# A change to a kernel

A Trainium2 kernel in raw Bass. Each change is traced through the code before it is run; then its result is given, and at the end why.

## The inputs

From the reference program:

~~~python
kernel_name = 'mk_seq_postln_d2_jaxref_r8_3eb1c5'
~~~

The reference program's inputs, by name, type and shape:

~~~text
L0_attn_x: float32 [16, 256, 128]
L0_attn_norm_scale: float32 [128]
L0_attn_wq: float32 [128, 16, 64]
L0_attn_wk: float32 [128, 16, 64]
L0_attn_wv: float32 [128, 16, 64]
L0_attn_w_out: float32 [16, 64, 128]
L0_attn_b_out: float32 [128]
L0_ffn_router_w: float32 [128, 8]
L0_ffn_router_b: float32 [8]
L0_ffn_sw1: float32 [128, 256]
L0_ffn_sb1: float32 [256]
L0_ffn_sw2: float32 [256, 128]
L0_ffn_sb2: float32 [128]
L0_ffn_rw1: float32 [8, 128, 256]
L0_ffn_rb1: float32 [8, 256]
L0_ffn_rw2: float32 [8, 256, 128]
L0_ffn_rb2: float32 [8, 128]
L1_attn_Wqkv: float32 [384, 128]
L1_attn_Wproj: float32 [128, 128]
L1_attn_bproj: float32 [128]
L1_ffn_router_w: float32 [8, 128]
L1_ffn_w1: float32 [8, 512, 128]
L1_ffn_w2: float32 [8, 128, 512]
~~~

## The kernel

This version passes the check below. Parts that the changes do not touch are left out, as marked.

~~~python
import concourse.bass as bass
from concourse import mybir
from contextlib import ExitStack
F32 = mybir.dt.float32
ALU = mybir.AluOpType
ACT = mybir.ActivationFunctionType
AX = mybir.AxisListType
P = 128
ROWS, S, D = 16, 256, 128
NT = S // P
H, DH = 16, 64
HP = H // 2
E = 8
HID0, HID1 = 256, 512
M0, M1 = HID0 // P, HID1 // P
# ... lines 16 to 80 stand in the diff
def count_units(it):
    seen = {k: 0 for k in BANKS}
    for units in [PRE] + [pe_units(i) for i in range(it)]:
        for _, bank in units:
            seen[bank] += 1
    return seen
class Iteration:
    def __init__(self, it, step, banks):
        self.it, self.step, self.banks = it, step, banks
        self.a, self.b, self.c = it < ROWS, 1 <= it <= ROWS, 2 <= it <= ROWS + 1
        self.next = it < ROWS - 1
        seen, self.nth = count_units(it), {}
        self.per = {k: 0 for k in BANKS}
        for name, bank in pe_units(it):
# ... lines 95 to 97 left out
    def at(self, lag, per, k):
        return (self.it - lag) * per + k + self.step * per
    def fill(self, name, before=0):
        bank, n = self.nth[name]
        return self.banks[bank][1], n - before + self.step * self.per[bank]
    def drain(self, name, before=0):
        bank, n = self.nth[name]
        return self.banks[bank][2], n - before + self.step * self.per[bank]
    def bank(self, name):
        return self.banks[self.nth[name][0]][0]
class Before(Iteration):
    def __init__(self, banks):
        self.it, self.step, self.banks = -1, 0, banks
        self.a = self.b = self.c = False
        self.next = True
        self.nth, self.per = {"HT": ("A0", 1)}, {k: 0 for k in BANKS}
def transformer_blocks(nc, x_in, norm_scale, wq_in, wk_in, wv_in, wo_in, b_out_in,
# ... lines 115 to 117 left out
    with ctx:
        def sb(name, *shape):
            return ctx.enter_context(nc.sbuf_tensor(name, list(shape), F32))
        def sem(name):
            return ctx.enter_context(nc.semaphore(name))
        wq, wk, wv = (sb(n, P, H * DH) for n in ("wq", "wk", "wv"))
        wo = sb("wo", P, HP, D)
        nscale = sb("nscale", P, 1)
        b_out = sb("b_out", P, 1, D)
        bproj = sb("bproj", P, 1, D)
        router0 = sb("router0", P, E)
        router0_b = sb("router0_b", P, 1, E)
        router1 = sb("router1", P, E)
        up0 = sb("up0", P, E + 1, HID0)
        up0_b = sb("up0_b", P, E + 1, M0)
        down0 = sb("down0", P, E + 1, M0, D)
        down0_b = sb("down0_b", E + 1, D)
        wqkv1 = sb("wqkv1", P, 3 * D)
        wproj = sb("wproj", P, D)
        up1 = sb("up1", P, E, HID1)
        down1 = sb("down1", P, E, M1, D)
        ident = sb("ident", P, P)
        minus_half, ln_eps, rms_eps, one_over_d = (sb(n, P, NT) for n in ("minus_half", "ln_eps", "rms_eps", "one_over_d"))
        x_row = sb("x_row", P, NT, D)
        x_plus = sb("x_plus", P, NT, D)
        squares = sb("squares", P, NT, D)
        sum_sq = sb("sum_sq", P, NT)
        mean_sq = sb("mean_sq", P, NT)
        rms_inv = sb("rms_inv", P, NT)
        h_row = sb("h_row", P, NT, D)
        hT = sb("hT", P, S)
# ... lines 149 to 155 stand in the diff
        oT = sb("oT", P, HP, S)
        y1 = sb("y1", P, NT, D)
        x1 = sb("x1", P, NT, D)
        x1T = sb("x1T", P, S)
        hid0 = sb("hid0", P, E + 1, M0, S)
        y2 = sb("y2", P, NT, D)
        x2 = sb("x2", P, NT, D)
# ... lines 163 to 173 stand in the diff
        aoT = sb("aoT", P, S)
        y3 = sb("y3", P, NT, D)
        x3 = sb("x3", P, NT, D)
        x3T = sb("x3T", P, S)
        hid1 = sb("hid1", P, E, M1, S)
        y4 = sb("y4", P, NT, D)
        x4 = sb("x4", P, NT, D)
        logits = [sb(f"logits{i}", P, NT, E) for i in range(2)]
        top8 = [sb(f"top8_{i}", P, NT, 8) for i in range(2)]
        top2 = [sb(f"top2_{i}", P, NT, 8) for i in range(2)]
        marked = [sb(f"marked{i}", P, NT, E) for i in range(2)]
        shifted = [sb(f"shifted{i}", P, NT, E) for i in range(2)]
        rexp = [sb(f"rexp{i}", P, NT, E) for i in range(2)]
        rsum = [sb(f"rsum{i}", P, NT) for i in range(2)]
        gates = [sb(f"gates{i}", P, NT, E + 1) for i in range(2)]
        gates0T = sb("gates0T", E + 1, S)
# ... lines 190 to 193 left out
        banks = {}
        for n in BANKS:
            t = ctx.enter_context(nc.psum_tensor(f"bank_{n}", [P, 512], F32))
            banks[n] = (t, sem(f"filled_{n}"), sem(f"drained_{n}"))
        w_loaded = sem("w_loaded")
        consts_ready = sem("consts_ready")
        wq_scaled = sem("wq_scaled")
        x_loaded = sem("x_loaded")
        sq_ready = sem("sq_ready")
        rms_ready = sem("rms_ready")
        h_ready = sem("h_ready")
        xplus_ready = sem("xplus_ready")
        max_ready = sem("max_ready")
        stats_ready = [sem(f"stats_ready{i}") for i in range(4)]
        std_ready = [sem(f"std_ready{i}") for i in range(4)]
        ln_ready = [sem(f"ln_ready{i}") for i in range(4)]
        shifted_ready = [sem(f"shifted_ready{i}") for i in range(2)]
        rexp_ready = [sem(f"rexp_ready{i}") for i in range(2)]
        gates_ready = sem("gates_ready")
# ... lines 213 to 218 stand in the diff
        def run(eng, body, before=None):
            if before:
                before(Before(banks))
            for it in range(FIRST):
                body(Iteration(it, 0, banks))
            with eng.Fori(0, LAST - FIRST + 1) as step:
                body(Iteration(FIRST, step, banks))
            for it in range(LAST + 1, ROWS + 2):
# ... lines 227 to 232 stand in the diff
        def _(sp):
            def load(dst, src):
                sp.dma_start(dst, src).then_inc(w_loaded, 16)
                n_loads[0] += 16
            def load_x(row):
                sp.dma_start(x_row[:], x_in[row, :, :].rearrange("(t p) d -> p t d", p=P)).then_inc(x_loaded, 16)
            def replicate(src, n):
                return bass.AP(src.tensor, src.offset, [[0, P], [1, n]])
            load_x(0)
            sp.dma_start(nscale[:], norm_scale.rearrange("(p a) -> p a", a=1)).then_inc(stored, 16)
            for dst, src in ((wv, wv_in), (wq, wq_in), (wk, wk_in)):
                load(dst[:], src.rearrange("d h e -> d (h e)"))
            load(wo[:], wo_in.rearrange("h e d -> (h e) d").rearrange("(s p) d -> p s d", p=P))
            load(b_out[:, 0, :], replicate(b_out_in, D))
            load(bproj[:, 0, :], replicate(bproj_in, D))
            load(router0_b[:, 0, :], replicate(router0_b_in, E))
            load(router0[:], router0_in)
            load(router1[:], router1_in)
            load(up0[:, 0:E, :], rw1_in.rearrange("e d h -> d e h"))
            load(up0[:, E, :], sw1_in)
            load(up0_b[:, 0:E, :], rb1_in)
            load(up0_b[:, E, :], sb1_in)
            load(down0[:, 0:E, :, :].rearrange("p e k d -> p (e k) d"), rw2_in.rearrange("e h d -> (e h) d").rearrange("(k p) d -> p k d", p=P))
            load(down0[:, E, :, :], sw2_in.rearrange("(k p) d -> p k d", p=P))
            load(down0_b[0:E, :], rb2_in)
            load(down0_b[E:E + 1, :], sb2_in.rearrange("(a d) -> a d", a=1))
# ... lines 259 to 262 left out
            def body(v):
                if v.next:
                    sp.wait_ge(h_ready, v.at(0, 1, 1))
                    sp.wait_ge(xplus_ready, v.at(0, 1, 1))
                    load_x(v.it + 1 + v.step)
                if v.c:
                    sp.wait_ge(ln_ready[3], v.at(2, 1, 1))
                    sp.dma_start(out[v.it - 2 + v.step, :, :].rearrange("(t p) d -> p t d", p=P), x4[:]).then_inc(stored, 16)
            run(sp, body)
            sp.wait_ge(stored, 16 * (ROWS + 1))
        @block.gpsimd
        def _(pool):
            g = nc.gpsimd
            g.memset(ident[:], 0.0).then_inc(consts_ready, 1)
            pool.wait_ge(consts_ready, 1)
            g.affine_select(out=ident[:], in_=ident[:], compare_op=ALU.not_equal, fill=1.0, base=0,
# ... lines 279 to 281 left out
            for i in range(2):
                g.memset(top2[i][:], -3.0e38)
                g.memset(gates[i][:, :, E:E + 1], 1.0)
            g.memset(ln_eps[:], LN_EPS)
            g.memset(rms_eps[:], RMS_EPS)
            g.memset(one_over_d[:], 1.0 / D).then_inc(consts_ready, 1)
            pool.wait_ge(consts_ready, 2)
            pool.wait_ge(w_loaded, n_loads[0])
            def inverse_std(v, i, lag):
                pool.wait_ge(stats_ready[i], v.at(lag, 1, 1))
                settled(pool, g.tensor_tensor(var_eps[i][:], mv[i][:, :, 1], ln_eps[:], ALU.add))
                g.tensor_tensor(std_inv[i][:], var_eps[i][:], minus_half[:], ALU.pow).then_inc(std_ready[i], 1)
            def rms(v):
                pool.wait_ge(sq_ready, v.at(-1, 1, 1))
                settled(pool, g.tensor_tensor(mean_sq[:], sum_sq[:], one_over_d[:], ALU.mult))
                settled(pool, g.tensor_tensor(mean_sq[:], mean_sq[:], rms_eps[:], ALU.add))
                g.tensor_tensor(rms_inv[:], mean_sq[:], minus_half[:], ALU.pow).then_inc(rms_ready, 1)
            def plus(v):
                pool.wait_ge(x_loaded, v.at(-1, 16, 16))
# ... lines 301 to 325 stand in the diff
            def before(v):
                rms(v)
                plus(v)
            run(pool, body, before)
        @block.scalar
        def _(act):
            sc = nc.scalar
            act.wait_ge(w_loaded, n_loads[0])
            act.wait_ge(consts_ready, 2)
            sc.activation(wq[:], wq[:], ACT.Copy, scale=float(DH) ** -0.5).then_inc(wq_scaled, 1)
            def squares_of(v):
                act.wait_ge(x_loaded, v.at(-1, 16, 16))
                for t in range(NT):
                    ins = sc.activation(squares[:, t, :], x_row[:, t, :], ACT.Square, accum_out=sum_sq[:, t:t + 1])
                ins.then_inc(sq_ready, 1)
            def copy_out(v, name, dst, src):
                act.wait_ge(*v.fill(name))
                sc.activation(dst, src, ACT.Copy).then_inc(v.drain(name)[0], 1)
            def v_out(v, n):
                t, half = n // 2, n % 2
                copy_out(v, f"V{n}", v_aug[:, t, half * 8:half * 8 + 8, 0:DH],
                         v.bank(f"V{n}")[:, :].rearrange("p (h e) -> p h e", e=DH))
            def qk_out(v, s):
                copy_out(v, f"QK{s}", qk[:, s % 2], v.bank(f"QK{s}")[:, :].rearrange("p (a n) -> p a n", a=2))
# ... lines 350 to 356 stand in the diff
                copy_out(v, f"T{h}", probsT[:, h % 2], v.bank(f"T{h}")[:, :].rearrange("p (k q) -> p k q", k=NT))
            def router_exp(v, i):
                lag = i + 1
# ... lines 360 to 366 stand in the diff
                for m in range(M0):
                    ins = sc.activation(hid0[:, u, m, :], v.bank(f"U0_{u}")[:, m * S:(m + 1) * S], ACT.Gelu,
                                        bias=up0_b[:, u, m:m + 1])
                ins.then_inc(v.drain(f"U0_{u}")[0], 1)
            def gelu1(v, u):
                act.wait_ge(*v.fill(f"U1_{u}"))
# ... lines 373 to 423 stand in the diff
            ve = nc.vector
            dve.wait_ge(w_loaded, n_loads[0])
            dve.wait_ge(stored, 16)
            dve.wait_ge(consts_ready, 2)
            def head_max(v, h):
# ... lines 429 to 437 stand in the diff
                settled(dve, ve.reciprocal(row_inv[:], o[:, :, DH]))
                ve.tensor_tensor(o_row[:, s % 2].rearrange("p t j e -> p (t j) e"), o[:, :, 0:DH],
                                 row_inv[:].rearrange("p (n a) -> p n a", a=1).broadcast_to([P, NT * 2, DH]),
                                 ALU.mult).then_inc(v.drain(f"O{s}")[0], 1)
            def ln_stats(v, i, y, lag):
                for t in range(NT):
                    settled(dve, ve.bn_stats(stats[i][:, t, :], y[:, t, :]))
                for t in range(NT):
                    ins = ve.bn_aggr(mv[i][:, t, :], stats[i][:, t, :])
                ins.then_inc(stats_ready[i], 1)
            def ln_apply(v, i, y, dst, lag):
                dve.wait_ge(std_ready[i], v.at(lag, 1, 1))
                for t in range(NT):
                    ins = ve.tensor_scalar(dst[:, t, :], y[:, t, :], mv[i][:, t, 0:1], std_inv[i][:, t:t + 1],
                                           ALU.subtract, ALU.mult)
                ins.then_inc(ln_ready[i], 1)
            def route(v, i):
                for t in range(NT):
                    settled(dve, ve.max(top8[i][:, t, :], logits[i][:, t, :]))
                settled(dve, ve.tensor_copy(top2[i][:, :, 0:2], top8[i][:, :, 0:2]))
                for t in range(NT):
                    settled(dve, ve.match_replace(marked[i][:, t, :], top2[i][:, t, :], logits[i][:, t, :], -3.0e38))
                ve.tensor_tensor(shifted[i][:], logits[i][:], top8[i][:, :, 0:1].broadcast_to([P, NT, E]),
                                 ALU.subtract).then_inc(shifted_ready[i], 1)
                settled(dve, ve.tensor_tensor(marked[i][:], marked[i][:], logits[i][:], ALU.not_equal))
            def gate(v, i, lag):
                dve.wait_ge(rexp_ready[i], v.at(lag, 1, 1))
                settled(dve, ve.reduce_sum(rsum[i][:], rexp[i][:], AX.X))
                settled(dve, ve.reciprocal(rsum[i][:], rsum[i][:]))
                settled(dve, ve.tensor_tensor(marked[i][:], marked[i][:], rexp[i][:], ALU.mult))
                ins = ve.tensor_tensor(gates[i][:, :, 0:E], marked[i][:], rsum[i][:].rearrange("p (t a) -> p t a", a=1).broadcast_to([P, NT, E]),
                                       ALU.mult)
# ... lines 470 to 502 stand in the diff
            def input_norm(v):
                dve.wait_ge(rms_ready, v.at(-1, 1, 1))
                dve.wait_ge(x_loaded, v.at(-1, 16, 16))
                for t in range(NT):
                    ins = ve.tensor_scalar(h_row[:, t, :], x_row[:, t, :], rms_inv[:, t:t + 1], None, ALU.mult)
# ... lines 508 to 589 stand in the diff
                    input_norm(v)
            run(dve, body, input_norm)
        @block.tensor
        def _(pe):
            te = nc.tensor
            pe.wait_ge(consts_ready, 2)
            pe.wait_ge(w_loaded, n_loads[0])
            pe.wait_ge(wq_scaled, 1)
            def tokens(t):
                return slice(t * P, (t + 1) * P)
            def transpose_row(bank, src):
                for t in range(NT):
                    ins = te.transpose(bank[0:src.shape[2], tokens(t)], src[:, t, :], ident[:])
                return ins
            def wait_drained(v, name, source):
                if v.nth[source][0] != v.nth[name][0]:
                    pe.wait_ge(*v.drain(source))
            def unit(v, name):
# ... lines 608 to 617 stand in the diff
                    h = int(name[1:])
                    s, r = h // 2, slice(h % 2 * DH, h % 2 * DH + DH)
                    wait_drained(v, name, f"QK{s}")
                    for t in range(NT):
                        ins = te.matmul(bank[:, t * S:(t + 1) * S], qk[r, s % 2, 0, tokens(t)], qk[r, s % 2, 1, :], start=True, stop=True)
                    return ins
                if name[0] == "T":
                    h = int(name[1:])
# ... lines 626 to 632 stand in the diff
                    wait_drained(v, name, f"O{s}")
                    return transpose_row(bank, o_row[:, s % 2].rearrange("p t j e -> p t (j e)"))
                if name == "OUT":
                    wait_drained(v, name, f"OT{HP - 1}")
                    for t in range(NT):
                        for s in range(HP):
                            ins = te.matmul(bank[:, tokens(t)], oT[:, s, tokens(t)], wo[:, s, :], start=s == 0, stop=s == HP - 1)
# ... lines 640 to 645 stand in the diff
                        for t in range(NT):
                            col = (t * 2 + j) * (DH + 1)
                            for k in range(NT):
                                ins = te.matmul(bank[:, col:col + DH + 1], probsT[:, j, k, tokens(t)], v_aug[:, k, h, :],
                                                start=k == 0, stop=k == NT - 1)
                    return ins
                if name == "X1T":
                    pe.wait_ge(ln_ready[0], v.at(0, 1, 1))
                    return transpose_row(bank, x1)
                if name == "X2T":
                    pe.wait_ge(ln_ready[1], v.at(1, 1, 1))
                    return transpose_row(bank, x2)
                if name == "X3T":
                    pe.wait_ge(ln_ready[2], v.at(1, 1, 1))
                    return transpose_row(bank, x3)
                if name == "HT":
                    pe.wait_ge(h_ready, v.at(-1, 1, 1))
                    return transpose_row(bank, h_row)
                if name in ("R0", "R1"):
                    xT, w = ((x1T, router0), (x3T, router1))[int(name[1])]
                    wait_drained(v, name, "X1T" if name == "R0" else "X3T")
                    for t in range(NT):
                        ins = te.matmul(bank[:, t * E:(t + 1) * E], xT[:, tokens(t)], w[:], start=True, stop=True)
                    return ins
                if name == "WT0":
                    pe.wait_ge(gates_ready, v.at(1, 1, 1))
                    return transpose_row(bank, gates[0])
                if name[:3] == "U0_":
                    e = int(name[3:])
                    for m in range(M0):
                        ins = te.matmul(bank[:, m * S:(m + 1) * S], up0[:, e, tokens(m)], x1T[:], start=True, stop=True)
                    return ins
                if name[:3] == "U1_":
                    u = int(name[3:])
                    for m in range(2):
                        ins = te.matmul(bank[:, m * S:(m + 1) * S], up1[:, u // 2, tokens(u % 2 * 2 + m)], x3T[:], start=True, stop=True)
                    return ins
                if name == "D0base":
                    wait_drained(v, name, "WT0")
                    for t in range(NT):
                        for k in range(M0):
# ... lines 687 to 696 stand in the diff
                                                down[:, e, k, :], start=k == 0, stop=k == m - 1)
                    return ins
                if name in ("LQ0", "LQ1"):
                    t = int(name[2])
                    wait_drained(v, name, "X2T")
                    return te.matmul(bank[:, 0:3 * D], x2T[:, tokens(t)], wqkv1[:], start=True, stop=True)
                if name == "AOT":
                    pe.wait_ge(ao_ready, v.at(1, NT, NT))
                    return transpose_row(bank, ao[:].rearrange("p t h d -> p t (h d)"))
                assert name == "PROJ"
                wait_drained(v, name, "AOT")
                for t in range(NT):
                    ins = te.matmul(bank[:, tokens(t)], aoT[:, tokens(t)], wproj[:], start=True, stop=True)
                return ins
            def drained_ht(v):
                if v.it == 0:
                    return banks["A0"][2], 1
                bank, n = Iteration(v.it - 1, v.step, banks).nth["HT"]
                return banks[bank][2], n + v.step * v.per[bank]
            def body(v):
                for name, bank in (pe_units(v.it) if v.it >= 0 else PRE):
                    free, count = v.drain(name, before=1)
                    if v.it > 0 or count:
                        pe.wait_ge(free, count)
                    unit(v, name).then_inc(v.fill(name)[0], 1)
# ... lines 722 to 747 left out
~~~

## The check

Each version is built for the chip and then run in the instruction-level simulator with its race detector on. The run must end, and the outputs must be finite and agree with the reference within bounds. A version can fail by a data race, a semaphore race, a deadlock, NaN or inf, wrong values, a read of memory that it has not written, or a refusal by the build. The simulator fills memory that was never written with NaN and refuses most reads of bytes that still belong to an earlier tile.

## Change 1, to the kernel above

~~~diff
--- before.py
+++ after.py
@@ -16,65 +16,48 @@
 NH1, DH1 = 16, 8
 LN_EPS, RMS_EPS = 1e-5, 1e-6
 FIRST, LAST = 2, ROWS - 2
-def slot_fill(it, s):
+FILL_B = {(0, 0): ["WT0"], (0, 1): ["D0p0", "D0p1"], (1, 0): ["D0p2"], (1, 1): ["D0p3", "D0base"],
+          (2, 1): ["X2T"], (3, 0): ["LQ0", "LQ1"]}
+FILL_C = {(2, 0): ["D1e0"], (2, 1): ["D1e1"], (3, 1): ["D1e2"], (4, 0): ["D1e3"], (5, 0): ["D1e4"],
+          (6, 0): ["D1e5"]}
+def fill_units(it, s, place):
     b, c = 1 <= it <= ROWS, 2 <= it <= ROWS + 1
-    out = []
-    if b:
-        out += {0: ["D0base", "D0p0", "D0p1"], 1: ["D0p2", "D0p3"], 2: ["X2T"], 3: ["LQ0", "LQ1"],
-                6: [], 7: ["AOT", "PROJ"]}.get(s, [])
-    if c:
-        out += {3: ["D1p0"], 4: ["D1p1"], 5: ["D1p2"], 6: ["D1p3"]}.get(s, [])
-    return out
+    return (FILL_B.get((s, place), []) if b else []) + (FILL_C.get((s, place), []) if c else [])
 def pe_units(it):
     a, b, c, nxt = it < ROWS, 1 <= it <= ROWS, 2 <= it <= ROWS + 1, it < ROWS - 1
     order = []
-    turn = {"A": 0, "F": 0, "G": 0}
-    def put(name, ring):
-        banks = {"A": ["A0", "A1"], "F": ["F0", "F1"], "G": ["F0", "F1", "T0", "T1"]}.get(ring, [ring])
-        order.append((name, banks[turn.get(ring, 0) % len(banks)]))
-        if ring in turn:
-            turn[ring] += 1
-    if a:
-        for n in ["V0", "V1", "V2", "V3", "QK0", "QK1"]:
-            put(n, "A")
-        put("S0", "S0")
-        put("S1", "S1")
-    if b:
-        put("WT0", "F")
+    rings = {"A": ["A0", "A1"], "F": ["F0", "F1"], "G": ["F0", "F1", "T0", "T1"]}
+    turn = {k: 0 for k in rings}
+    def put(ring, *names, on=True):
+        for name in names if on else ():
+            banks = rings.get(ring, [ring])
+            order.append((name, banks[turn.get(ring, 0) % len(banks)]))
+            if ring in turn:
+                turn[ring] += 1
+    put("A", "QK0", on=a)
+    put("S0", "S0", on=a)
+    put("S1", "S1", on=a)
+    put("A", "QK1", "V0", "V1", "V2", "V3", on=a)
     for s in range(HP):
-        if a:
-            put(f"T{2 * s}", "T0")
-            put(f"T{2 * s + 1}", "T1")
-            if s + 2 < HP:
-                put(f"QK{s + 2}", "A")
-            if s + 1 < HP:
-                put(f"S{2 * s + 2}", "S0")
-                put(f"S{2 * s + 3}", "S1")
-        for n in slot_fill(it, s):
-            put(n, "F")
-        if a:
-            put(f"O{s}", "A")
-            if s:
-                put(f"OT{s - 1}", "A")
-    if a:
-        put(f"OT{HP - 1}", "A")
-        put("OUT", "A")
-    if b:
-        put("X3T", "F")
-        put("R1", "F")
-        for u in range(8):
-            put(f"U1_{u}", "G")
-    if a:
-        put("X1T", "A")
-        put("R0", "A")
-    if b:
-        for u in range(8, 2 * E):
-            put(f"U1_{u}", "G")
-    if a:
-        for u in range(E + 1):
-            put(f"U0_{u}", "G")
-    if nxt:
-        put("HT", "A")
+        put("S0", f"S{2 * s + 2}", on=a and s + 1 < HP)
+        put("S1", f"S{2 * s + 3}", on=a and s + 1 < HP)
+        put("A", f"O{s - 1}", on=a and s >= 1)
+        put("A", f"OT{s - 2}", on=a and s >= 2)
+        put("F", *fill_units(it, s, 0))
+        put("T0", f"T{2 * s}", on=a)
+        put("T1", f"T{2 * s + 1}", on=a)
+        put("A", f"QK{s + 2}", on=a and s + 2 < HP)
+        put("F", *fill_units(it, s, 1))
+    put("A", f"O{HP - 1}", f"OT{HP - 2}", on=a)
+    put("F", "D1e6", on=c)
+    put("A", f"OT{HP - 1}", "OUT", on=a)
+    put("F", "D1e7", on=c)
+    put("F", "AOT", "PROJ", on=b)
+    put("A", "X1T", "R0", on=a)
+    put("G", *[f"U0_{u}" for u in range(E + 1)], on=a)
+    put("F", "X3T", "R1", on=b)
+    put("G", *[f"U1_{u}" for u in range(2 * E)], on=b)
+    put("A", "HT", on=nxt)
     return order
 PRE = [("HT", "A0")]
 BANKS = ["S0", "S1", "T0", "T1", "A0", "A1", "F0", "F1"]
@@ -149,7 +132,7 @@
         v_aug = sb("v_aug", P, NT, H, DH + 1)
         qk = sb("qk", P, 2, 2, S)
         neg_max = sb("neg_max", P, H, NT)
-        probs = sb("probs", P, 2, NT, S)
+        probs = sb("probs", P, 2, 2, NT, S)
         probsT = sb("probsT", P, 2, NT, S)
         row_inv = sb("row_inv", P, NT * 2)
         o_row = sb("o_row", P, 2, NT, 2, DH)
@@ -163,11 +146,11 @@
         x2_plus = sb("x2_plus", P, NT, D)
         x2T = sb("x2T", P, S)
         qkv1 = sb("qkv1", P, NT, NH1, 3, DH1)
-        prod = sb("prod", P, NH1, NH1, DH1)
+        prod = sb("prod", P, NT, NH1, NH1, DH1)
         score1 = sb("score1", P, NT, NH1, NH1)
         max1 = sb("max1", P, NH1)
         exp1 = sb("exp1", P, NT, NH1, NH1)
-        pv1 = sb("pv1", P, NT, NH1, DH1, NH1)
+        pv1 = prod[:].rearrange("p t h (d x) c -> p t h d (x c)", d=DH1)
         sum1 = sb("sum1", P, NH1)
         inv1 = sb("inv1", P, NH1)
         ao = sb("ao", P, NT, NH1, DH1)
@@ -213,6 +196,7 @@
         x2plus_ready = sem("x2plus_ready")
         score_ready = sem("score_ready")
         exp1_ready = sem("exp1_ready")
+        prod_ready = sem("prod_ready")
         pv1_ready = sem("pv1_ready")
         ao_ready = sem("ao_ready")
         stored = sem("stored")
@@ -227,6 +211,10 @@
                 body(Iteration(it, 0, banks))
         def settled(eng, step):
             eng.drain()
+        def head_pairs(t, hs):
+            full = [P, hs.stop - hs.start, NH1, DH1]
+            return (qkv1[:, t, hs, 0, :].rearrange("p h (a d) -> p h a d", a=1).broadcast_to(full),
+                    qkv1[:, t, :, 1, :].rearrange("p (a g) d -> p a g d", a=1).broadcast_to(full))
         n_loads = [0]
         block = ctx.enter_context(nc.Block())
         @block.sync
@@ -301,25 +289,35 @@
                 if v.a:
                     pool.wait_ge(*v.drain("OUT"))
                 g.tensor_tensor(x_plus[:], x_row[:], b_out[:, 0:1, :].broadcast_to([P, NT, D]), ALU.add).then_inc(xplus_ready, 1)
+            def head_product(v):
+                pool.wait_ge(*v.drain("LQ0"))
+                for half in range(2):
+                    hs = slice(half * 8, half * 8 + 8)
+                    q, k = head_pairs(0, hs)
+                    ins = g.tensor_tensor(prod[:, 0, hs], q, k, ALU.mult)
+                ins.then_inc(prod_ready, 1)
+            def value_product(v, t):
+                pool.wait_ge(exp1_ready, v.at(1, NT, NT - t))
+                for half in range(2):
+                    hs = slice(half * 8, half * 8 + 8)
+                    ins = g.tensor_tensor(
+                        pv1[:, t, hs], exp1[:, t, hs].rearrange("p h (a g) -> p h a g", a=1).broadcast_to([P, 8, DH1, NH1]),
+                        qkv1[:, t, :, 2, :].rearrange("p g (a d) -> p a d g", a=1).broadcast_to([P, 8, DH1, NH1]), ALU.mult)
+                ins.then_inc(pv1_ready, 1)
             def body(v):
                 if v.b:
                     inverse_std(v, 1, 1)
                     pool.wait_ge(ln_ready[1], v.at(1, 1, 1))
                     g.tensor_tensor(x2_plus[:], x2[:], bproj[:, 0:1, :].broadcast_to([P, NT, D]), ALU.add).then_inc(x2plus_ready, 1)
-                    for t in range(NT):
-                        pool.wait_ge(exp1_ready, v.at(1, NT, t + 1))
-                        for half in range(2):
-                            hs = slice(half * 8, half * 8 + 8)
-                            ins = g.tensor_tensor(
-                                pv1[:, t, hs], exp1[:, t, hs].rearrange("p h (a g) -> p h a g", a=1).broadcast_to([P, 8, DH1, NH1]),
-                                qkv1[:, t, :, 2, :].rearrange("p g (a d) -> p a d g", a=1).broadcast_to([P, 8, DH1, NH1]), ALU.mult)
-                        ins.then_inc(pv1_ready, 1)
+                    head_product(v)
+                    value_product(v, 1)
+                    value_product(v, 0)
+                if v.a:
+                    inverse_std(v, 0, 0)
                 if v.c:
                     inverse_std(v, 3, 2)
                 if v.b:
                     inverse_std(v, 2, 1)
-                if v.a:
-                    inverse_std(v, 0, 0)
                 if v.next:
                     rms(v)
                     plus(v)
@@ -350,7 +348,7 @@
             def softmax_exp(v, h):
                 act.wait_ge(max_ready, v.at(0, H, h + 1))
                 for t in range(NT):
-                    ins = sc.activation(probs[:, h % 2, t, :], v.bank(f"S{h}")[:, t * S:(t + 1) * S], ACT.Exp,
+                    ins = sc.activation(probs[:, h // 2 % 2, h % 2, t, :], v.bank(f"S{h}")[:, t * S:(t + 1) * S], ACT.Exp,
                                         bias=neg_max[:, h, t:t + 1])
                 ins.then_inc(v.drain(f"S{h}")[0], 1)
             def probsT_out(v, h):
@@ -360,7 +358,7 @@
                 act.wait_ge(shifted_ready[i], v.at(lag, 1, 1))
                 sc.activation(rexp[i][:], shifted[i][:], ACT.Exp).then_inc(rexp_ready[i], 1)
             def head_exp(v, t):
-                act.wait_ge(score_ready, v.at(1, NT, t + 1))
+                act.wait_ge(score_ready, v.at(1, NT, NT - t))
                 sc.activation(exp1[:, t], score1[:, t], ACT.Exp, scale=1.0 / 8.0).then_inc(exp1_ready, 1)
             def gelu0(v, u):
                 act.wait_ge(*v.fill(f"U0_{u}"))
@@ -373,51 +371,55 @@
                 e, m = u // 2, u % 2 * 2
                 sc.activation(hid1[:, e, m:m + 2, :], v.bank(f"U1_{u}")[:, :].rearrange("p (m n) -> p m n", m=2),
                               ACT.Gelu).then_inc(v.drain(f"U1_{u}")[0], 1)
+            def fill_out(v, s, place):
+                for name in fill_units(v.it, s, place):
+                    if name == "X2T":
+                        copy_out(v, name, x2T[:], v.bank(name)[:, 0:S])
+                    if name in ("LQ0", "LQ1"):
+                        copy_out(v, name, qkv1[:, int(name[2])].rearrange("p h c d -> p (h c d)"), v.bank(name)[:, 0:3 * D])
             def body(v):
+                if v.a:
+                    qk_out(v, 0)
                 if v.b:
                     router_exp(v, 0)
                 if v.c:
                     router_exp(v, 1)
                 if v.a:
+                    softmax_exp(v, 0)
+                    softmax_exp(v, 1)
+                    qk_out(v, 1)
                     for n in range(4):
                         v_out(v, n)
-                    qk_out(v, 0)
-                    qk_out(v, 1)
-                    softmax_exp(v, 0)
-                    softmax_exp(v, 1)
                 for s in range(HP):
+                    if v.a and s + 1 < HP:
+                        softmax_exp(v, 2 * s + 2)
+                        softmax_exp(v, 2 * s + 3)
+                    if v.a and s >= 2:
+                        copy_out(v, f"OT{s - 2}", oT[:, s - 2, :], v.bank(f"OT{s - 2}")[:, 0:S])
+                    fill_out(v, s, 0)
+                    if v.b and s == 4:
+                        head_exp(v, 1)
+                    if v.b and s == 5:
+                        head_exp(v, 0)
                     if v.a:
+                        probsT_out(v, 2 * s)
                         probsT_out(v, 2 * s + 1)
                         if s + 2 < HP:
                             qk_out(v, s + 2)
-                        if s + 1 < HP:
-                            softmax_exp(v, 2 * s + 2)
-                            softmax_exp(v, 2 * s + 3)
-                    if v.b:
-                        if s == 2:
-                            copy_out(v, "X2T", x2T[:], v.bank("X2T")[:, 0:S])
-                        if s == 3:
-                            for t in range(NT):
-                                copy_out(v, f"LQ{t}", qkv1[:, t].rearrange("p h c d -> p (h c d)"), v.bank(f"LQ{t}")[:, 0:3 * D])
-                        if s == 4:
-                            head_exp(v, 0)
-                        if s == 5:
-                            head_exp(v, 1)
-                        if s == 7:
-                            copy_out(v, "AOT", aoT[:], v.bank("AOT")[:, 0:S])
-                    if v.a and s:
-                        copy_out(v, f"OT{s - 1}", oT[:, s - 1, :], v.bank(f"OT{s - 1}")[:, 0:S])
-                if v.a:
-                    copy_out(v, f"OT{HP - 1}", oT[:, HP - 1, :], v.bank(f"OT{HP - 1}")[:, 0:S])
-                if v.b:
-                    copy_out(v, "X3T", x3T[:], v.bank("X3T")[:, 0:S])
+                    fill_out(v, s, 1)
+                if v.a:
+                    for s in (HP - 2, HP - 1):
+                        copy_out(v, f"OT{s}", oT[:, s, :], v.bank(f"OT{s}")[:, 0:S])
+                if v.b:
+                    copy_out(v, "AOT", aoT[:], v.bank("AOT")[:, 0:S])
+                if v.a:
+                    for u in range(E + 1):
+                        gelu0(v, u)
+                if v.next:
+                    squares_of(v)
+                if v.b:
                     for u in range(2 * E):
                         gelu1(v, u)
-                if v.next:
-                    squares_of(v)
-                if v.a:
-                    for u in range(E + 1):
-                        gelu0(v, u)
             run(act, body, squares_of)
         @block.vector
         def _(dve):
@@ -429,9 +431,6 @@
                 dve.wait_ge(*v.fill(f"S{h}"))
                 ve.tensor_reduce(neg_max[:, h, :], v.bank(f"S{h}")[:, :].rearrange("p (t k) -> p t k", t=NT),
                                  AX.X, ALU.max, negate=True).then_inc(max_ready, 1)
-            def probsT_out(v, h):
-                dve.wait_ge(*v.fill(f"T{h}"))
-                ve.tensor_copy(probsT[:, h % 2], v.bank(f"T{h}")[:, :].rearrange("p (k q) -> p k q", k=NT)).then_inc(v.drain(f"T{h}")[0], 1)
             def o_out(v, s):
                 dve.wait_ge(*v.fill(f"O{s}"))
                 o = v.bank(f"O{s}")[:, 0:NT * 2 * (DH + 1)].rearrange("p (n e) -> p n e", e=DH + 1)
@@ -470,33 +469,33 @@
                 if i == 0:
                     ins.then_inc(gates_ready, 1)
                 settled(dve, ins)
-            def mix(v, name, i, pair, acc, first):
+            def mix(v, name, i, experts, acc, first):
                 dve.wait_ge(*v.fill(name))
-                y = v.bank(name)[:, :].rearrange("p (j t d) -> p j t d", j=2, t=NT)
-                for j in range(2):
+                y = v.bank(name)[:, 0:len(experts) * NT * D].rearrange("p (j t d) -> p j t d", j=len(experts), t=NT)
+                for j, e in enumerate(experts):
+                    src = first if e == 0 else acc
                     for t in range(NT):
-                        e = 2 * pair + j
-                        src = first if first is not None and j == 0 else acc
                         ins = ve.scalar_tensor_tensor(acc[:, t, :], y[:, j, t, :], gates[i][:, t, e:e + 1], src[:, t, :],
                                                       ALU.mult, ALU.add)
-                        if j == 1 and t == NT - 1:
-                            ins.then_inc(v.drain(name)[0], 1)
-                        settled(dve, ins)
+                    if e == experts[-1]:
+                        ins.then_inc(v.drain(name)[0], 1)
+                    settled(dve, ins)
+            def head_product(v):
+                dve.wait_ge(*v.drain("LQ1"))
+                q, k = head_pairs(1, slice(0, NH1))
+                settled(dve, ve.tensor_tensor(prod[:, 1], q, k, ALU.mult))
             def head_scores(v, t):
-                dve.wait_ge(*v.drain(f"LQ{t}"))
-                full = [P, NH1, NH1, DH1]
-                q = qkv1[:, t, :, 0, :].rearrange("p h (a d) -> p h a d", a=1).broadcast_to(full)
-                k = qkv1[:, t, :, 1, :].rearrange("p (a g) d -> p a g d", a=1).broadcast_to(full)
-                settled(dve, ve.tensor_tensor(prod[:], q, k, ALU.mult))
-                settled(dve, ve.reduce_sum(score1[:, t], prod[:], AX.X))
+                if t == 0:
+                    dve.wait_ge(prod_ready, v.at(1, 1, 1))
+                settled(dve, ve.reduce_sum(score1[:, t], prod[:, t], AX.X))
                 settled(dve, ve.reduce_max(max1[:], score1[:, t], AX.X))
                 ve.tensor_tensor(score1[:, t], score1[:, t], max1[:].rearrange("p (h a) -> p h a", a=1).broadcast_to([P, NH1, NH1]),
                                  ALU.subtract).then_inc(score_ready, 1)
             def head_mix(v, t):
-                dve.wait_ge(exp1_ready, v.at(1, NT, t + 1))
+                dve.wait_ge(exp1_ready, v.at(1, NT, NT - t))
                 settled(dve, ve.reduce_sum(sum1[:], exp1[:, t], AX.X))
                 settled(dve, ve.reciprocal(inv1[:], sum1[:]))
-                dve.wait_ge(pv1_ready, v.at(1, NT, t + 1))
+                dve.wait_ge(pv1_ready, v.at(1, NT, NT - t))
                 settled(dve, ve.reduce_sum(ao[:, t], pv1[:, t], AX.X))
                 ve.tensor_tensor(ao[:, t], ao[:, t], inv1[:].rearrange("p (h a) -> p h a", a=1).broadcast_to([P, NH1, DH1]),
                                  ALU.mult).then_inc(ao_ready, 1)
@@ -508,82 +507,90 @@
                 ins.then_inc(h_ready, 1)
                 dve.wait_ge(*v.fill("HT"))
                 ve.tensor_scalar(hT[:], v.bank("HT")[:, 0:S], nscale[:, 0:1], None, ALU.mult).then_inc(v.drain("HT")[0], 1)
+            def residual(v, name, y, x):
+                dve.wait_ge(*v.fill(name))
+                ve.tensor_tensor(y[:], v.bank(name)[:, 0:NT * D].rearrange("p (t d) -> p t d", t=NT),
+                                 x[:], ALU.add).then_inc(v.drain(name)[0], 1)
+                dve.drain()
+            def transposed_out(v, name, xT):
+                dve.wait_ge(*v.fill(name))
+                ve.tensor_copy(xT[:], v.bank(name)[:, 0:S]).then_inc(v.drain(name)[0], 1)
+            def fill_out(v, s, place):
+                for name in fill_units(v.it, s, place):
+                    if name == "WT0":
+                        dve.wait_ge(*v.fill("WT0"))
+                        ve.tensor_copy(gates0T[:], v.bank("WT0")[0:E + 1, 0:S]).then_inc(v.drain("WT0")[0], 1)
+                    if name[:3] == "D0p":
+                        p = int(name[3:])
+                        mix(v, name, 0, (2 * p, 2 * p + 1), y2, x1)
+                    if name == "D0base":
+                        residual(v, name, y2, y2)
+                        ln_stats(v, 1, y2, 1)
+                    if name[:3] == "D1e":
+                        mix(v, name, 1, (int(name[3:]),), y4, x3)
             def body(v):
                 if v.b:
                     gate(v, 0, 1)
-                    dve.wait_ge(*v.fill("WT0"))
-                    ve.tensor_copy(gates0T[:], v.bank("WT0")[0:E + 1, 0:S]).then_inc(v.drain("WT0")[0], 1)
+                if v.a:
+                    head_max(v, 0)
+                    head_max(v, 1)
                 if v.c:
                     gate(v, 1, 2)
-                if v.a:
-                    head_max(v, 0)
-                    head_max(v, 1)
                 for s in range(HP):
-                    if v.a:
-                        probsT_out(v, 2 * s)
-                        if s + 1 < HP:
-                            head_max(v, 2 * s + 2)
-                            head_max(v, 2 * s + 3)
+                    if v.a and s + 1 < HP:
+                        head_max(v, 2 * s + 2)
+                        head_max(v, 2 * s + 3)
+                    if v.a and s >= 1:
+                        o_out(v, s - 1)
+                    if v.b and s == 2:
+                        ln_apply(v, 1, y2, x2, 1)
+                    fill_out(v, s, 0)
                     if v.b:
-                        if s == 0:
-                            dve.wait_ge(*v.fill("D0base"))
-                            ve.tensor_tensor(y2[:], v.bank("D0base")[:, 0:NT * D].rearrange("p (t d) -> p t d", t=NT),
-                                             x1[:], ALU.add).then_inc(v.drain("D0base")[0], 1)
-                            dve.drain()
-                            mix(v, "D0p0", 0, 0, y2, None)
-                            mix(v, "D0p1", 0, 1, y2, None)
-                        if s == 1:
-                            mix(v, "D0p2", 0, 2, y2, None)
-                            mix(v, "D0p3", 0, 3, y2, None)
-                            ln_stats(v, 1, y2, 1)
-                            ln_apply(v, 1, y2, x2, 1)
                         if s == 3:
+                            head_product(v)
+                        if s == 5:
                             head_scores(v, 0)
-                        if s == 4:
-                            head_scores(v, 1)
-                        if s == 5:
-                            head_mix(v, 0)
-                        if s == 6:
+                        if s == 7:
                             head_mix(v, 1)
-                    if v.c:
-                        if s >= 3 and s < 7:
-                            mix(v, f"D1p{s - 3}", 1, s - 3, y4, x3 if s == 3 else None)
-                        if s == 7:
-                            ln_stats(v, 3, y4, 2)
-                    if v.b and s == 7:
-                        dve.wait_ge(*v.fill("PROJ"))
-                        dve.wait_ge(x2plus_ready, v.at(1, 1, 1))
-                        ve.tensor_tensor(y3[:], v.bank("PROJ")[:, 0:NT * D].rearrange("p (t d) -> p t d", t=NT),
-                                         x2_plus[:], ALU.add).then_inc(v.drain("PROJ")[0], 1)
-                        dve.drain()
-                        ln_stats(v, 2, y3, 1)
-                    if v.a:
-                        o_out(v, s)
-                if v.b:
-                    ln_apply(v, 2, y3, x3, 1)
+                    fill_out(v, s, 1)
+                    if v.b and s == 3:
+                        head_scores(v, 1)
+                if v.a:
+                    o_out(v, HP - 1)
                 if v.c:
-                    dve.wait_ge(stored, v.at(2, 16, 16))
-                    ln_apply(v, 3, y4, x4, 2)
-                if v.a:
-                    dve.wait_ge(*v.fill("OUT"))
+                    mix(v, "D1e6", 1, (6,), y4, x3)
+                if v.a:
                     dve.wait_ge(xplus_ready, v.at(0, 1, 1))
-                    ve.tensor_tensor(y1[:], v.bank("OUT")[:, 0:NT * D].rearrange("p (t d) -> p t d", t=NT),
-                                     x_plus[:], ALU.add).then_inc(v.drain("OUT")[0], 1)
-                    dve.drain()
+                    residual(v, "OUT", y1, x_plus)
                     ln_stats(v, 0, y1, 0)
+                if v.c:
+                    mix(v, "D1e7", 1, (7,), y4, x3)
+                    ln_stats(v, 3, y4, 2)
+                if v.b:
+                    head_mix(v, 0)
+                if v.a:
                     ln_apply(v, 0, y1, x1, 0)
                 if v.b:
-                    dve.wait_ge(*v.fill("R1"))
-                    ve.tensor_copy(logits[1][:], v.bank("R1")[:, 0:NT * E].rearrange("p (t e) -> p t e", t=NT)).then_inc(v.drain("R1")[0], 1)
-                if v.a:
-                    dve.wait_ge(*v.fill("X1T"))
-                    ve.tensor_copy(x1T[:], v.bank("X1T")[:, 0:S]).then_inc(v.drain("X1T")[0], 1)
+                    dve.wait_ge(x2plus_ready, v.at(1, 1, 1))
+                    residual(v, "PROJ", y3, x2_plus)
+                    ln_stats(v, 2, y3, 1)
+                if v.a:
+                    transposed_out(v, "X1T", x1T)
                     dve.wait_ge(*v.fill("R0"))
                     ve.tensor_tensor(logits[0][:], v.bank("R0")[:, 0:NT * E].rearrange("p (t e) -> p t e", t=NT),
                                      router0_b[:, 0:1, :].broadcast_to([P, NT, E]), ALU.add).then_inc(v.drain("R0")[0], 1)
                     dve.drain()
+                if v.c:
+                    dve.wait_ge(stored, v.at(2, 16, 16))
+                    ln_apply(v, 3, y4, x4, 2)
+                if v.b:
+                    ln_apply(v, 2, y3, x3, 1)
+                if v.a:
                     route(v, 0)
                 if v.b:
+                    transposed_out(v, "X3T", x3T)
+                    dve.wait_ge(*v.fill("R1"))
+                    ve.tensor_copy(logits[1][:], v.bank("R1")[:, 0:NT * E].rearrange("p (t e) -> p t e", t=NT)).then_inc(v.drain("R1")[0], 1)
                     dve.drain()
                     route(v, 1)
                 if v.next:
@@ -608,10 +615,11 @@
                 bank = v.bank(name)
                 if name[0] == "V":
                     n = int(name[1:])
-                    pe.wait_ge(*drained_ht(v))
                     return te.matmul(bank[:, :], hT[:, tokens(n // 2)], wv[:, n % 2 * 512:n % 2 * 512 + 512], start=True, stop=True)
                 if name[:2] == "QK":
                     s = int(name[2:])
+                    if s == 0:
+                        pe.wait_ge(*drained_ht(v))
                     te.matmul(bank[:, 0:S], wq[:, tokens(s)], hT[:], start=True, stop=True)
                     return te.matmul(bank[:, S:2 * S], wk[:, tokens(s)], hT[:], start=True, stop=True)
                 if name[0] == "S":
@@ -626,7 +634,7 @@
                     pe.wait_ge(*v.drain(f"S{h}"))
                     for k in range(NT):
                         for t in range(NT):
-                            ins = te.transpose(bank[:, k * S + t * P:k * S + (t + 1) * P], probs[:, h % 2, t, tokens(k)], ident[:])
+                            ins = te.transpose(bank[:, k * S + t * P:k * S + (t + 1) * P], probs[:, h // 2 % 2, h % 2, t, tokens(k)], ident[:])
                     return ins
                 if name[:2] == "OT":
                     s = int(name[2:])
@@ -640,6 +648,9 @@
                     return ins
                 if name[0] == "O":
                     s = int(name[1:])
+                    if s == 0:
+                        for n in range(2, 4):
+                            wait_drained(v, name, f"V{n}")
                     for j in range(2):
                         h = 2 * s + j
                         wait_drained(v, name, f"T{h}")
@@ -687,10 +698,10 @@
                             te.matmul(bank[:, tokens(t)], hid0[:, E, k, tokens(t)], down0[:, E, k, :], start=k == 0, stop=False)
                         ins = te.matmul(bank[:, tokens(t)], gates0T[:, tokens(t)], down0_b[:], start=False, stop=True)
                     return ins
-                if name[:3] in ("D0p", "D1p"):
-                    hid, down, m = ((hid0, down0, M0), (hid1, down1, M1))[int(name[1])]
-                    for j in range(2):
-                        e = 2 * int(name[3:]) + j
+                if name[:3] in ("D0p", "D1e"):
+                    hid, down, m, n = ((hid0, down0, M0, 2), (hid1, down1, M1, 1))[int(name[1])]
+                    for j in range(n):
+                        e = n * int(name[3:]) + j
                         for t in range(NT):
                             for k in range(m):
                                 ins = te.matmul(bank[:, (j * NT + t) * P:(j * NT + t + 1) * P], hid[:, e, k, tokens(t)],
~~~

### Trace

1. The hunks in order.
 - Schedule: `slot_fill` becomes `FILL_B`, `FILL_C` and `fill_units`; `pe_units` is rewritten over the rings A0/A1, F0/F1 and G, plus S0/S1/T0/T1; `D1p*` becomes `D1e0..7`.
 - `probs` gains a parity dimension; `prod` gains NT; `pv1` becomes a view of `prod`; `prod_ready` is new.
 - `head_pairs` is added. On Pool: `head_product`, `value_product` and a new order of `inverse_std`.
 - Scalar: order changes, `head_exp` does t=1 first, all `probsT_out` move here.
 - Vector: `mix` by expert list, `head_product`, `residual`, a new body order.
 - Tensor: the `drained_ht` wait moves to QK0, O0 waits on V2/V3, and the new `probs` and `D1e` indexing.

2. Bank assignment for a full trip. Ring A: QK0 A0, QK1 A1, V0 A0, V1 A1, V2 A0, V3 A1. Slot 0: QK2 A0. Slot 1: O0 A1, QK3 A0. Slot 2: O1 A1, OT0 A0, QK4 A1. Slot 3: O2 A0, OT1 A1, QK5 A0. Slot 4: O3 A1, OT2 A0, QK6 A1. Slot 5: O4 A0, OT3 A1, QK7 A0. Slot 6: O5 A1, OT4 A0. Slot 7: O6 A1, OT5 A0. Tail: O7 A1, OT6 A0, OT7 A1, OUT A0, X1T A1, R0 A0, HT A1. The next trip's QK0 is on A0.

3. Does each PE unit's drain wait still cover its sources? The rule `wait_drained` skips the wait when source and unit share a bank, since `v.drain(name, before=1)` covers every earlier unit on it.
 - S0 waits on QK0. S2 and S3 wait on QK1; QK1 is drained by scalar.
 - O0 on A1 waits T0/T1, and V2 (A0). V3 and V1 are on A1 and covered by before=1. V0 is on A0 before V2, and V2's drain count includes it. This closes.
 - OUT (A0) waits OT7 (A1), whose count includes OT1, OT3. OT0, 2, 4, 6 are on A0 and covered by before=1; OT5 on A0 also. This closes.
 - R0 (A0) waits X1T (A1).
 - U0 units read `x1T` with no wait, but follow R0 on the PE queue, which waited. U1 follows R1 likewise.

4. Ring F: WT0 F0, D0p0 F1, D0p1 F0, D0p2 F1, D0p3 F0, D0base F1. At c, slot 2: D1e0 F0 (place 0), then place 1 X2T F1, D1e1 F0. Slot 3: LQ0 F1, LQ1 F0, D1e2 F1. Slot 4 D1e3 F0, slot 5 D1e4 F1, slot 6 D1e5 F0. Then D1e6 F1, D1e7 F0, AOT F1, PROJ F0, X3T F1, R1 F0. LQ0 shares X2T's bank; LQ1 (F0) waits X2T.

5. D0base reads `gates0T` and `hid0`. `wait_drained(v, name, "WT0")` covers F0, with F1 through before=1. D0p0 comes first and reads `hid0` written by `gelu0` in the previous trip. The U0 units ran on G: F0, F1, T0, T1 cycle. Where is the wait for the D0p units, D0p0 first, on the drains of U0 on T0/T1 (u=2, 3, 6, 7)?
 - The units printed before it: T-bank units T0, T1 come after place 0 of slot 0; D0p0 is in place 1, after T0 and T1 in PE order. T0's before=1 wait covers all earlier drains on bank T0, T1's on bank T1. F0/F1 are covered by own waits. This closes when `a` holds.
 - At it=16, `a` is false: no T units, so of the bank waits only those on F0 and F1 stand before D0p0. U0_0..8 from it=15 are on F0, F1, T0, T1, F0, F1, T0, T1, F0. After those in it=15 come X3T, R1 and U1_0..15, G turn continuing at 9: F1, T0, T1, F0, ... U1_15 is turn 24, on F0. D0p0 on F1 needs everything earlier on F1 drained, and U1_12 is turn 21, F1. Scalar runs gelu0 entirely before gelu1 in order, so the U1 drains stand after every gelu0; the Trainium skill gives ScalarE as strict FIFO. The increment of a later activation follows the earlier ones.

6. D1e0 needs `hid1` expert 0: U1_0 and U1_1 of the previous trip, on F1 (turn 9) and T0. With `a`, T units cover; at it=16, 17 D1e0 waits on F0 which held U1_15 (turn 24), the last gelu1. At it=17 no `a`, no `b`: its U1 units from it=16 start at turn 0: U1_0 F0 ... U1_15 T1. D1e0 is the first F unit, on F0; before=1 covers up to U1_12 on F0. D1e0 reads U1_0/U1_1 hid, drained earlier. D1e1 on F1 is covered by U1_13. D1e7 reads U1_14 (T0) and U1_15 (T1): D1e7 is on F1, and before=1 there needs the drain of D1e5, by vector. Does anything order U1_14's gelu, drained on T0, against it? D1e2 on F0 waits only on D1e0's drain by vector. Vector in it=17 runs `gate(v, 1, 2)`, which waits `rexp_ready[1]`, a scalar activation issued in it=17 after every gelu1 of it=16. D1e2's wait on D1e0's drain therefore follows it. D1e7 is ordered through scalar FIFO.

7. `probs` parity and `softmax_exp`. Head h uses slot (h//2%2, h%2); head 4 overwrites head 0. `softmax_exp(4)` waits `max_ready` for 4, after S4 was filled. On PE, S4 (slot 1, start) follows T0 in slot 0, so the transpose of head 0 precedes S4; MATMULs complete in program order. It closes. Trip start: head 0 over head 12 of the previous trip, long after. S2's bank S0 waits for S0's drain by `softmax_exp(0)`. `qk[:, s % 2]`: QK2 out overwrites qk 0; scalar waits QK2's fill, which follows S0 and S1 on PE. Sound.

8. `probsT[:, h%2]`: `probsT_out(2)` waits T2's fill. T2 in slot 1 comes after O0 in PE order, which reads probsT 0. Sound. T2's source wait is `v.drain("S2")`.

9. `o_row[:, s%2]`: `o_out(s)` writes after O{s} fills. `o_out(2)` against OT0's read: slot 3 emits O2 after OT0 in slot 2. Sound. `row_inv`: `o_out(s)` reads it through the multiply, the next `reciprocal` rewriting it after intervening vector instructions and drains at `mix`. With `head_max` between up to `o_out(5)`; slot 7 has none before `o_out(6)`, and at the tail `o_out(7)` follows slot 7's o_out(6) with only `head_mix(1)` under b, at it=0 nothing. This WAR stays on one in-order queue, and the unprinted first part of `o_out` did the same work.

10. Order deadlock for a full trip, scalar against PE. PE: QK0, S0, S1, QK1, V0 (A0 after QK0). Scalar: QK0 out, `router_exp(0)`, `router_exp(1)`, exp 0, 1, QK1 out, V outs. `router_exp` waits on `shifted_ready` of the earlier trip's `route`. Fine. Slot 1 PE: S4, S5, O0 (waits T0, T1 drains), D0p2, T2, T3, QK3, D0p3, D0base. Vector slot 1: head_max 4, 5, `o_out(0)`, D0p2 mix, D0p3, D0base with stats. Same order.
 - Slot 2 vector: head_max, o_out(1), `ln_apply(1)` which waits Pool std 1, whose stats are ready; D1e0, then D1e1. PE: S6, S7, O1, OT0, D1e0, T4, T5, QK4, X2T, D1e1. X2T waits `ln_ready[1]`, signalled before D1e0's mix. Bank F1 free after D0base's drain. No cycle.
 - Slot 3 vector: o_out(2), `head_product` (waits LQ1 drain by scalar), D1e2, `head_scores(1)`. PE: LQ0, LQ1 in place 0; LQ1 on F0 waits for D1e1's drain, already by vector in slot 2. LQ0 needs X2T out (scalar slot 2, place 1). Scalar slot 3: exp 8, 9 waits head_max 8, 9 before head_product. Sound.
 - Scalar slot 4: `head_exp(1)` waits score_ready count 1; slot 5 `head_exp(0)` waits 2, produced by vector slot 5 `head_scores(0)`, placed before nothing scalar is holding: vector slot 5 does head_max 12, 13, `o_out(4)`. PE O4 needs T8/T9 outs (scalar slot 4). `head_scores(0)` needs Pool's `prod_ready`. Pool: `head_product` after x2_plus. Sound.
 - Pool then `value_product(1)`, `(0)`, and `inverse_std(0)`. Vector slot 7 `head_mix(1)` waits exp1 count 1, pv1 count 1. Later `head_mix(0)`.
 - Tail vector: mix D1e6, OUT, stats 0, D1e7, stats 3, head_mix(0), `ln_apply(0)` waiting Pool. Pool order std 0, std 3, std 2 matches. PE: O7, OT6, D1e6, OT7, OUT, D1e7, AOT, PROJ, X1T. AOT waits ao_ready, signalled before ln_apply(0). PROJ waits AOT out by scalar, after OT7. Vector's PROJ residual follows ln_apply(0). PE X1T waits ln_ready[0]. R1 and X3T after the U0s: U0 needs scalar gelu0, x1T. Vector `ln_apply(2)` precedes. No cycle.

11. `pv1` overlays `prod`. `rearrange("p t h (d x) c -> p t h d (x c)", d=8)`: 16 g × 8 c is 128 elements, giving [8, 16], contiguous. Pool writes pv1[t=1] after `exp1_ready` 1, which follows `head_scores(1)`'s settled reduce of prod[1]. pv1[0] waits count 2, after score 0. Next trip: Pool's `head_product` writes prod[0] over pv1[0] that vector's `head_mix(0)` reads; the Pool wait is LQ0's drain of the next trip, and Pool's `inverse_std(2)` already waited stats 2 after it. Vector's `prod[:, 1]` follows head_mix(1)'s settled reduce of pv1[1] on its own queue.

12. `qkv1` reuse: LQ0 out of the next trip overwrites Pool's `value_product(0)` reads. LQ is reached after PROJ, i.e. after `pv1_ready` 2 through vector. `exp1[:, 1]` rewrite follows likewise. `score1[:, t]` is rewritten next trip after exp1 count seen by `head_mix`. `head_pairs` with `hs` on Pool: q [8,16,8] broadcast; k `[P,1,16,8]` to [P,8,16,8]. Legal, SBUF only.

13. `prod_ready` is incremented once a trip; `v.at(1,1,1)` is it-1+1 = it. At it=1, value 1. Pool's two halves carry the increment on the second only; do the cores finish both? Each Q7 takes instructions in order on its own 16 partitions, and completion needs all eight cores. Closed, as in the former `value_product`.

14. `mix`: `src = first if e == 0 else acc`. D0p0 with (0,1): e=0 takes x1, then y2. D0base adds y2 via `residual(y2, y2)`. `gates[0]` reads: mix on vector itself. `settled` runs after both t. Its drain increment for `experts[-1]` sits on the last t, after earlier t in order. D1e bank columns 0:256. `y4` first written at D1e0 from x3; x3 is rewritten by `ln_apply(2)` at the trip's end, after D1e0. But `y4` is read by `ln_apply(3)` in the same trip. Sound. x1 is rewritten after D0p0. y2, rewritten in D0p0 after last trip's `ln_apply(1)`.

15. `hid0` overwrite: gelu0 waits U0 fill, after D0 units on PE. `hid1`: gelu1 after D1e7. `x2T`: next trip. `gates[0]`: `gate` runs at the next trip's start, WT0 read by PE earlier. `logits`, `marked`, `shifted[1]` for route 1 at the trip's end, after gate(1). `rexp[0]` follows.
 - `route(v, 0)` after R0: `marked[0]` is last written with a drain, then `ln_apply`s; `gate(v,0,1)` reads it next trip. `gates[1]` in trip c: `gate(1)` rewrites after D1e7 mixes. 

16. `ln_stats(0)` issues `bn_stats`, settled, then `bn_aggr`, incrementing; `ln_apply` reads `mv` on the vector queue after waiting Pool's `std_ready`, itself after `stats_ready`. `mv[3]`, `std_inv[3]` likewise.
 - The `head_mix` tail multiply into `ao` has an increment and PE waits it: `v.at(1, NT, NT)` both. `head_mix(0)` rewrites `sum1`, `inv1` while `head_mix(1)`'s multiply may be in flight? Between them stand `dve.drain()` calls in `residual` at slot tail (a), or mixes; at it=16 D1e6 mix drains (c). At it=1 OUT's residual drains. Closed.
 - `max1`: `head_scores(1)` in slot 3, its subtract reading `max1`; `head_scores(0)` drains after reduce_sum. `score1[:,t]` is disjoint.

17. `hT`: V and QK units read it; QK0 waits `drained_ht`, and V follows QK0 on PE. `input_norm` rewrites after HT's fill, after all. For it=0, HT is PRE on A0, count 1, matching `banks["A0"][2], 1`. QK0's own A0 wait agrees.
 - `v_aug` rewrite in the next trip: V0 out waits V0's fill, after O7. `oT[:, s]` rewritten after OUT read. `x_plus`: `plus` waits OUT drain (same trip), now signalled by `residual`. `wait_drained` for QK{s} covers S.
 - `squares_of` moved before gelu1: `sum_sq` overwritten after Pool's `rms` of the previous trip, which preceded h_ready, HT and QK0. Closed. `x_row` reload: `load_x` awaits h_ready and xplus_ready; `squares` precedes those through rms.

18. Fori per-trip constancy: FIRST=2 to LAST=14, `next` true to 14; each trip uses one bank map, so counts step by `per`. The next QK0 wait on `drained_ht` for step: `Iteration(it-1, ...)` at it=2 takes HT's bank and count from trip 1, though. Trip 1 (no c) has HT on ring A; ring A does not depend on b or c, so A1's per is equal. Closed.

19. PSUM sharing: each unit's `free` wait keeps its writes behind the bank's earlier readers. X3T on F: turn F continues, 16 F units before it in a c-trip; U0 on G starts at F0 with D1e/PROJ earlier on F0. U0_0 waits PROJ's drain (F0), by vector after ln_apply(0), before X1T out. Scalar gelu0 waits only fills. X3T on F1 waits U0_5 drain (scalar). Vector at that point waits for X3T after `route(0)`. No loop.

20. Every suspicion closed. The riskiest new access is Pool's `pv1` write over `prod`, ordered by `exp1_ready` after the settled reduction of the same t; next is D0p0's read of `hid0` at it=16, ordered by scalar FIFO through the U1 drains. Lines left out (the `settled` users in `o_out`, `inverse_std` constants) are untouched. The forecast is a pass, with residual risk in cross-engine ordering that only transitive semaphores give.

Verdict before the run: it passes the check (chance of passing: 76 in 100).

### Result

The version passed the check.

## Why change 1 passed

A near version failed with a data race:

~~~text
RaceCondition: Single-core race (core 0)
READ(x_plus) without proper synchronization with prior op WRITE(x_plus) which is Pool instruction #20, but this READ is only synchronized with Pool instructions through #19.
Prior Instruction I-137 :  PL TensorTensor wait:S[x_loaded]>=16 out=[dt.float32@x_plus_set:[[256, 128], [1, 256]]] in=[dt.float32@x_row_set:[[256, 128], [1, 256]], dt.float32@b_out_set:[[128, 128], [0, 2], [1, 128]]] op=AluOpType.add  update:S[xplus_ready]++1
[cut]
~~~

From that version to this one:

~~~diff
--- before.py
+++ after.py
@@ -561,4 +561,5 @@
                     mix(v, "D1e6", 1, (6,), y4, x3)
                 if v.a:
+                    dve.wait_ge(xplus_ready, v.at(0, 1, 1))
                     residual(v, "OUT", y1, x_plus)
                     ln_stats(v, 0, y1, 0)
~~~

The new x_plus read was the easiest thing to lose. Change 1 folds the old OUT code into `residual`, which waits only on `v.fill(name)`, a TensorE semaphore. The Pool write is ordered by the separate line `dve.wait_ge(xplus_ready, v.at(0, 1, 1))` before `residual(v, "OUT", y1, x_plus)`. On the first trip its target is 0 + 1 = 1, the increment that the prelude's `plus` puts on `xplus_ready`.

The near version lacks only that line, and its run reports the x_plus race. The prior write is I-137, `wait:S[x_loaded]>=16`, Pool instruction #20. The reader is synchronized only through #19, likely the `rms_inv` pow: Pool's `before` runs `rms(v)` then `plus(v)`, and VectorE waits on `rms_ready` in `input_norm`. The message does not name the reader; it is likely the OUT residual of trip 0. Nothing in PE's path to OUT waits on `plus`.

The deciding rule comes from the message: a wait on an earlier Pool instruction does not cover the next one. The Trainium skill agrees that engines are ordered only through semaphores. The other moved accesses keep ordering lines, such as `pool.wait_ge(exp1_ready, v.at(1, NT, NT - t))` before pv1 overwrites prod.

On a chip. No chip run of this version is shown, and a pass in the simulator leaves that open.

The trace in hindsight. The forecast was right, but the x_plus read was not closed: step 17 treats only its rewrite after OUT, and steps 10 and 20 pass over the `xplus_ready` wait. Steps 3 to 7 and 11 carried the rest.

False: step 19, "16 F units before it in a c-trip": 19 precede X3T. Step 6, "at it=16, 17 D1e0 waits on F0 which held U1_15": for 17 that unit was on T1, as the step later says. Step 15, "with a drain, then `ln_apply`s": those precede `route(v, 0)`. Step 9, "the unprinted first part of `o_out`": it is printed; at the tail row_inv is protected because O7 waits for O6's drain on A1. Step 20 repeats that `o_out` lines are left out. The pass settles the simulator's ordering doubts only.

To carry over. When a residual add is folded into a helper that waits only for its PSUM bank, check that the other operand's producer, if it runs on another engine, is still covered by a wait before the call, first of all on the first trip, where a wait on an earlier instruction of that producer engine is not enough.
